# A change to a kernel

A Trainium2 kernel in raw Bass. Each change is traced through the code before it is run; then its result is given, and at the end why.

## The inputs

The reference program's inputs, by name, type and shape:

~~~text
x: float32 [8, 512, 256]
condB_tauraws: float32 [8]
cond_256: float32 [8, 64]
condB_bn2: float32 [8]
cond_1024: float32 [8, 256]
itok_B_0_2: int32 [8]
L0_cond_tau_ctx: float32 []
L0_cond_Wg: float32 [256, 512]
L0_cond_bg: float32 [256]
L0_cond_Wn1: float32 [64, 256]
L0_cond_bn1: float32 [64]
L0_cond_Wsoma: float32 [256, 256]
L0_cond_bsoma: float32 [256]
L0_cond_Wtemp: float32 [256, 256]
L0_cond_btemp: float32 [256]
L0_cond_Wout: float32 [256, 256]
L0_cond_gamma: float32 [256]
L0_cond_beta: float32 [256]
L1_cond_expert_wi: float32 [4, 256, 1024]
L1_cond_expert_wo: float32 [4, 1024, 256]
L1_cond_share_wi: float32 [3, 256, 1024]
L1_cond_share_wo: float32 [3, 1024, 256]
L1_cond_gate_vecs: float32 [3, 4]
L1_cond_gate_w1: float32 [1024, 256]
L1_cond_gate_w2: float32 [256, 4]
~~~

## The kernel

This version passes the check below. Parts that the changes do not touch are left out, as marked.

~~~python
from contextlib import ExitStack
import numpy as np
import concourse.bass as bass
from concourse import mybir
ALU = mybir.AluOpType
ACT = mybir.ActivationFunctionType
F32 = mybir.dt.float32
F32R = mybir.dt.float32r
I32 = mybir.dt.int32
AX_X = mybir.AxisListType.X
P = 128
B, T, E = 8, 512, 256
CT = E // P
D = 8
# ... lines 15 to 26 left out
NU = 4
TT = T // P
LN_EPS = 1e-5
W_N1, W_N2, W_GATE, W_SOMA, W_TEMP, W_OUT, W_ALL = np.cumsum(
    [0, CT * P, P, 2 * CT * E, CT * E, CT * E, CT * E]).tolist()
W_PARTS = (slice(0, W_GATE), slice(W_GATE, W_SOMA), slice(W_SOMA, W_ALL))
(C_BG, C_BSOMA, C_BTEMP, C_GAMMA, C_BETA, C_BN1, C_BN2, C_BLEND, C_TAU, C_GV, C_ALL) = np.cumsum(
    [0, CT, CT, CT, CT, CT, 1, 1, CT * D, D + 1, TYPES * NE]).tolist()
PLAN_TENSOR = {
    0.5: ["mod_hidden"], 1.5: ["soma"], 2.5: ["mod", "gate_hidden"], 4.5: ["wgate"],
    24.5: ["tgate"], 27.5: ["out"], 31.5: ["turn"],
}
PLAN_SCALAR = {
    1: ["mod_hidden"], 2: ["soma"], 3: ["mod"], 4: ["gate_exp"], 5: ["wgate"],
    23.5: ["temp_hi"], 25: ["tgate"], 26: ["sg_hi"], 29: ["ln_sqrt"], 32.5: ["turn"], 34: ["x2_hi"],
    36: ["next_x_hi"], 38.5: ["next_ctx_hi"],
}
PLAN_VECTOR = {
    0.5: ["gate_part"], 1.5: ["mod_hidden_lo"], 3.5: ["gate_logits"],
    4.5: ["gate_soft", "mix1", "mix2"], 5.5: ["mix3"], 6: ["gated"], 6.5: ["mix0"],
    24: ["temp_lo"], 25.5: ["sg"], 26: ["sg_lo"], 28.5: ["ln_stats"], 29.5: ["ln_norm"], 33: ["x2"], 34.5: ["x2_lo"],
    36.5: ["next_x_lo"], 37: ["next_ctx_scan"], 39: ["next_ctx_lo"],
}
for _d in range(D):
    PLAN_VECTOR[7.5 + 2 * _d] = [f"ema_in{_d}"]
    PLAN_VECTOR[8.5 + 2 * _d] = [f"ema_out{_d}"]
PLAN_SYNC = {
    3: ["mod"], 4: ["modb0", "modb1"], 8: ["store"], 10: ["modb2"], 14: ["modb3"], 33: ["next_x"],
}
PLANS = {"sync": PLAN_SYNC, "tensor": PLAN_TENSOR, "scalar": PLAN_SCALAR, "vector": PLAN_VECTOR, "gpsimd": {}}
# ... lines 57 to 71 stand in the diff
MIX_ORDER = (1, 2, 3, 0)
HALF = T // 2
FINAL_OWN = P
AUX_BANKS = {"mod_hidden": (0,), "mod": (1,), "gate_hidden": (0,)}
GATING = {"gate_hidden", "gate_logits", "gate_exp", "gate_part", "gate_soft",
          "mix0", "mix1", "mix2", "mix3", "store"}
def later(count):
    return not isinstance(count, int) or count > 0
def final(f):
    return isinstance(f, int) and f == B - 1
class Period:
    def __init__(self, n, f, n_parity, f_parity, aux_before, plans=PLANS):
        self.n, self.f, self.n_parity, self.f_parity, self.plans = n, f, n_parity, f_parity, plans
        orders = ([], [])
        for slot in sorted(plans["tensor"]):
# ... lines 87 to 92 stand in the diff
            if (self.f if name in GATING else self.n) is not None:
                yield name
def build(nc, x, w_ctx, params, types_row, types_all, shared_wi, shared_wo, expert_wi, expert_wo,
          gate_w1, gate_w2, out):
    mod_scratch = nc.dram_tensor("mod_scratch", [D, T], F32, kind="Internal").ap()
    with ExitStack() as ctx:
        def sb(name, shape, dt=F32):
            return ctx.enter_context(nc.sbuf_tensor(name, shape, dt))
        def sem(name):
            return ctx.enter_context(nc.semaphore(name))
# ... lines 103 to 105 left out
        raw_wo = sb("raw_wo", [P, 2, UT * E])
        wi_hi = sb("wi_hi", [P, 2, CT * UF], F32R)
        wi_lo = sb("wi_lo", [P, 2, CT * UF], F32R)
        wo_hi = sb("wo_hi", [P, 2, UT * E], F32R)
        wo_lo = sb("wo_lo", [P, 2, UT * E], F32R)
# ... lines 111 to 114 left out
        gw1 = sb("gw1", [P, 8, E])
        par = sb("par", [P, C_ALL])
        types_sb = sb("types_sb", [1, B], I32)
        types_b = sb("types_b", [P, B], I32)
        types_f = sb("types_f", [P, B])
        y = sb("y", [P, 5, CT, T])
        x2 = sb("x2", [P, 2, CT, T])
        x2_hi = sb("x2_hi", [P, 2, CT, T], F32R)
        x2_lo = sb("x2_lo", [P, 2, CT, T], F32R)
# ... lines 124 to 130 left out
        soma = sb("soma", [P, CT, T])
        gates = sb("gates", [P, CT, T])
        trace = sb("trace", [P, CT, T])
        modh = sb("modh", [P, T])
        modh_hi = sb("modh_hi", [P, T], F32R)
        modh_lo = sb("modh_lo", [P, T], F32R)
        mod = sb("mod", [D, T])
        modb = sb("modb", [P, 2, 2, T])
        normed = sb("normed", [P, TT, E])
# ... lines 140 to 146 left out
        wab = sb("wab", [P, 2, B])
        picks = sb("picks", [P, TYPES, B])
        wa_now = sb("wa_now", [P, 2])
        gpart = sb("gpart", [P, E])
        gw2 = sb("gw2", [P, 4, E])
# ... lines 152 to 165 left out
        ps_up = [ctx.enter_context(nc.psum_tensor(f"ps_up{i}", [P, T], F32)) for i in range(NU)]
        ps_down = [ctx.enter_context(nc.psum_tensor(f"ps_down{i}", [P, T], F32)) for i in range(CT)]
        ps_aux = [ctx.enter_context(nc.psum_tensor(f"ps_aux{i}", [P, T], F32)) for i in range(2)]
# ... lines 169 to 191 left out
        aux_ready = sems("aux_ready", 2)
# ... lines 193 to 201 left out
        modh_hi_ready = sem("modh_hi_ready")
# ... lines 203 to 241 left out
        warm = sem("warm")
        open_hidden = sem("open_hidden")
        open_modh = sem("open_modh")
# ... lines 245 to 257 left out
        open_temp = sem("open_temp")
        open_temp_hi = sem("open_temp_hi")
        open_temp_split = sem("open_temp_split")
        open_tgate = sem("open_tgate")
        open_tsig = sem("open_tsig")
        open_sg = sem("open_sg")
        open_sg_hi = sem("open_sg_hi")
# ... lines 265 to 271 stand in the diff
        open_std = sem("open_std")
        open_rstd = sem("open_rstd")
        open_normed = sem("open_normed")
        open_turn = sem("open_turn")
        open_base = sem("open_base")
        open_x2_hi = sem("open_x2_hi")
        open_x2_split = sem("open_x2_split")
# ... lines 279 to 283 left out
        open_modulation = y[:, 1:5, :, :]
        diag = gw1[:, :, :].rearrange("p k e -> p (k e)")
        open_traces = [trace[:, :, :], temporal[:, :, :], x2[:, 0, :, :], x2[:, 1, :, :], ctxt[:, :, :],
                       y[:, 0, :, :]]
        final_gates = normed[:, :, :].rearrange("p t e -> p (t e)")
        def half(h):
            return slice(h * HALF, (h + 1) * HALF)
# ... lines 291 to 298 stand in the diff
                        beside(s, k, p)
            def run(b, parity, p, last):
                for k in range(SLOTS):
                    for s in p.steps(eng, k):
                        beside(s, k, p)
# ... lines 304 to 321 stand in the diff
                   "gpsimd": nc.gpsimd}
        def unit_of(b, u):
            if u >= UNITS:
                b, u = b + 1, u - UNITS
            return b, u, b * UNITS + u, u % 2
        @block.sync
        def _(sp):
# ... lines 329 to 339 left out
            def source(shared, experts, b, u):
# ... lines 341 to 343 left out
                if (ffn, half) == (NS, 0) and shared is shared_wi:
                    at = b if isinstance(b, int) else bass.ds(b, 1)
                    cell = types_sb[0:1, b:b + 1] if isinstance(b, int) else types_sb[0:1, at]
# ... lines 347 to 349 left out
            def load_x(m):
                if later(m * 2):
                    sp.wait_ge(x2_ready, m * 2)
                row = x[m] if isinstance(m, int) else x[bass.ds(m, 1)].rearrange("o p f -> (o p) f")
                sp.dma_start(xt[:, :, :].rearrange("p c t -> p (c t)"), row).then_inc(x_loaded, 16)
            def mixture(b, k, parity, last):
                m = k // 4
                if k % 4 == 0 and not (last and m + 3 >= UNITS):
                    load_wi(b, m + 3)
                if k % 4 == 1 and not (last and m + 3 >= UNITS):
                    load_wo(b, m + 3)
            def beside(step, k, p):
# ... lines 362 to 364 left out
                elif step == "mod":
                    sp.wait_ge(mod_ready, n + 1)
                    sp.dma_start(mod_scratch, mod[:, :]).then_inc(mod_stored, 16)
# ... lines 368 to 375 left out
                elif step == "store" and final(f):
                    for c in range(CT):
# ... lines 378 to 380 left out
                        sp.dma_start(out[f][:, c * T:(c + 1) * T], x2[:, p.f_parity, c, :]).then_inc(last_stored[c], 16)
                elif step == "store":
                    sp.wait_ge(mixed, f * 8 + 8)
                    row = out[f] if isinstance(f, int) else out[bass.ds(f, 1)].rearrange("o p f -> (o p) f")
                    sp.dma_start(row, x2[:, p.f_parity, :, :].rearrange("p c t -> p (c t)")).then_inc(out_stored, 16)
# ... lines 386 to 396 left out
            sp.dma_start(mod_scratch, mod[:, :]).then_inc(mod_stored, 16)
# ... lines 398 to 404 left out
            sp.dma_start(y[:, 1, :, :].rearrange("p c t -> p (c t)"), x[1]).then_inc(open_x1, 16)
# ... lines 406 to 412 left out
            for _ in drive("sync", mixture, beside):
                pass
            sp.wait_ge(out_stored, (B - 1) * 16)
# ... lines 416 to 418 left out
        def _(pe):
            def product(ps, w_hi, w_lo, x_hi, x_lo, start, stop):
                pe.matmul(ps, w_hi, x_hi, start=start, stop=False)
                pe.matmul(ps, w_hi, x_lo, start=False, stop=False)
                return pe.matmul(ps, w_lo, x_hi, start=False, stop=stop)
            def up(b, k, parity, tokens=slice(0, T), done=True):
# ... lines 425 to 430 left out
                for c in range(CT):
                    at = slice(c * UF + j * P, c * UF + (j + 1) * P)
                    mm = product(ps, wi_hi[:, u % 2, at], wi_lo[:, u % 2, at], x2_hi[:, parity, c, tokens],
                                 x2_lo[:, parity, c, tokens], c == 0, c == CT - 1)
                if done:
                    mm.then_inc(up_done, 1)
            def down(b, k):
# ... lines 438 to 442 left out
                for c in range(CT):
                    at = slice(j * E + c * P, j * E + (c + 1) * P)
                    if k % TPF == 0 and ffn == 0 and later(b * 2):
                        pe.wait_ge(experts_ready, b * 2 - (1 - c))
                    if k % TPF == 0 and ffn > 0:
                        pe.wait_ge(y_ready, b * 8 + (2 * ffn - 1 + c))
                    mm = product(ps_down[c][:, :], wo_hi[:, u % 2, at], wo_lo[:, u % 2, at], hid_hi[:, k % NU, :],
# ... lines 450 to 455 stand in the diff
                    up(b + 1, k + LAG - SLOTS, 1 - parity)
                down(b, k)
            def modulation(ps):
                at = slice(W_N2, W_N2 + P)
                pe.matmul(ps, wc_hi[:, at], modh_hi[:, :], start=True, stop=False)
                return pe.matmul(ps, wc_hi[0:H1, at], modh_lo[0:H1, :], start=False, stop=True)
            def project(p, stage, terms):
                for m in range(CT):
                    if later(p.aux[m][stage]):
                        pe.wait_ge(aux_free[m], p.aux[m][stage])
                    for i, (w, xh, xl) in enumerate(terms):
                        at = slice(w + m * P, w + (m + 1) * P)
                        mm = product(ps_aux[m][:, :], wc_hi[:, at], wc_lo[:, at], xh, xl, i == 0, i == len(terms) - 1)
                    mm.then_inc(aux_ready[m], 1)
            def beside(step, k, p):
# ... lines 471 to 479 stand in the diff
                    if later(p.aux[0]["mod_hidden"]):
                        pe.wait_ge(aux_free[0], p.aux[0]["mod_hidden"])
                    for c in range(CT):
                        at = slice(W_N1 + c * P, W_N1 + (c + 1) * P)
                        mm = product(ps_aux[0][:, :], wc_hi[:, at], wc_lo[:, at], xg_hi[:, c, :], xg_lo[:, c, :],
                                     c == 0, c == CT - 1)
                    mm.then_inc(aux_ready[0], 1)
                elif step == "mod":
                    pe.wait_ge(modh_split, n + 1)
                    if later(p.aux[1]["mod"]):
                        pe.wait_ge(aux_free[1], p.aux[1]["mod"])
                    modulation(ps_aux[1][:, :]).then_inc(aux_ready[1], 1)
                elif step == "wgate":
                    pe.wait_ge(ctx_split, n + 1)
                    project(p, "wgate", x_terms(W_GATE) + c_terms(W_GATE + CT * E))
# ... lines 495 to 497 left out
                elif step == "out":
                    pe.wait_ge(sg_split, n)
                    for t in range(TT):
                        bank = t // 2
                        if t % 2 == 0:
                            if later(p.aux[bank]["out"]):
                                pe.wait_ge(aux_free[bank], p.aux[bank]["out"])
                        for c in range(CT):
                            tok = slice(t * P, (t + 1) * P)
                            at = slice(W_OUT + c * E, W_OUT + (c + 1) * E)
                            mm = product(ps_aux[bank][:, (t % 2) * E:(t % 2 + 1) * E], xg_hi[:, c, tok],
                                         xg_lo[:, c, tok], wc_hi[:, at], wc_lo[:, at], c == 0, c == CT - 1)
                        if t % 2 == 1:
                            mm.then_inc(aux_ready[bank], 1)
                elif step == "turn":
                    pe.wait_ge(normed_ready, n)
                    for c in range(CT):
                        if later(p.aux[c]["turn"]):
                            pe.wait_ge(aux_free[c], p.aux[c]["turn"])
                        for t in range(TT):
                            mm = pe.transpose(ps_aux[c][:, t * P:(t + 1) * P], normed[:, t, c * P:(c + 1) * P], ident[:, :])
                        mm.then_inc(aux_ready[c], 1)
                elif step == "gate_hidden":
                    pe.wait_ge(gate_part, f * 8 + 8)
                    if later(p.aux[0]["gate_hidden"]):
                        pe.wait_ge(aux_free[0], p.aux[0]["gate_hidden"])
                    pe.matmul(ps_aux[0][:, 0:E], ones[:, :], gpart[:, :], start=True, stop=True).then_inc(aux_ready[0], 1)
            def context(ps, w, xh, xl, start, stop, m=0):
                at = slice(w + m * P, w + (m + 1) * P)
                return product(ps, wc_hi[:, at], wc_lo[:, at], xh, xl, start, stop)
# ... lines 528 to 533 stand in the diff
                pe.wait_ge(wc_ready[0], 1)
                pe.wait_ge(x_ready, 1)
                for c in range(CT):
                    mm = context(ps_up[0][:, :], W_N1 + c * P, xg_hi[:, c, :], xg_lo[:, c, :], c == 0, c == CT - 1)
                mm.then_inc(open_hidden, 1)
                pe.wait_ge(wc_ready[1], 1)
                for m in range(CT):
                    for c in range(CT):
                        context(ps_aux[m][:, :], W_GATE + c * E, xg_hi[:, c, :], xg_lo[:, c, :], c == 0, False, m)
# ... lines 543 to 545 left out
                for m in range(CT):
                    for c in range(CT):
                        mm = context(ps_aux[m][:, :], W_GATE + (CT + c) * E, ct_hi[:, c, :], ct_lo[:, c, :], False,
                                     c == CT - 1, m)
                    mm.then_inc(open_wgate, 1)
                pe.wait_ge(open_select, OPEN_SPREAD)
                pe.wait_ge(mod_ready, 1)
                for d in range(OPEN_SPREAD):
                    pe.matmul(ps_up[d][:, :], select[:, d, :], mod[:, :], start=True, stop=True).then_inc(open_spread, 1)
                pe.wait_ge(wc_ready[2], 1)
                for m in range(CT):
                    for c in range(CT):
                        mm = context(ps_up[2 + m][:, :], W_SOMA + c * E, xg_hi[:, c, :], xg_lo[:, c, :], c == 0,
                                     c == CT - 1, m)
                    mm.then_inc(open_soma, 1)
                for d in range(D - 1):
                    for c in range(CT):
                        at = d * CT + c
                        pe.wait_ge(open_diag, at + 1)
                        pe.wait_ge(open_trace, at + 1)
                        pe.matmul(ps_down[c][:, :], diag[:, at * P:(at + 1) * P],
                                  open_traces[d % len(open_traces)][:, c, :], start=(d == 0), stop=(d == D - 2))\
                            .then_inc(open_sum, 1)
                for m in range(CT):
                    for c in range(CT):
                        pe.wait_ge(open_temp_split, c + 1)
# ... lines 572 to 577 stand in the diff
                    for t in range(2):
                        for c in range(CT):
                            tok = slice((2 * h + t) * P, (2 * h + t + 1) * P)
                            at = slice(W_OUT + c * E, W_OUT + (c + 1) * E)
                            mm = product(ps_up[h][:, t * E:(t + 1) * E], xg_hi[:, c, tok], xg_lo[:, c, tok],
# ... lines 583 to 595 stand in the diff
                        for t in range(2):
                            mm = pe.transpose(ps_up[2 + h][:, c * HALF + t * P:c * HALF + (t + 1) * P],
                                              normed[:, 2 * h + t, c * P:(c + 1) * P], ident[:, :])
                    mm.then_inc(open_turn, 1)
                fill("x2")
            opening()
# ... lines 602 to 607 left out
            fill("gate", ps_aux[1])
            for _ in way:
                pass
            fill("mix", ps_aux[1])
            pe.wait_ge(experts_ready, B * 2)
            for at, i in enumerate(MIX_ORDER):
                pe.wait_ge(final_diag, at + 1)
                mm = pe.matmul(ps_aux[1][:, FINAL_OWN:T], final_gates[:, i * P:(i + 1) * P],
                               y[:, y_at(i, (B - 1) % 2), 1, FINAL_OWN:T], start=(at == 0), stop=(at == 3))
            mm.then_inc(final_sum, 1)
        @block.scalar
        def _(act):
            def hi(out_ap, in_ap):
                return act.activation(out_ap, in_ap, ACT.Copy)
            def both(t):
                return t[:, :, :].rearrange("p c t -> p (c t)")
            def wi_round(b, u):
# ... lines 625 to 628 left out
                hi(wi_hi[:, buf, :], raw_wi[:, buf, :]).then_inc(wi_hi_ready, 1)
            def wo_round(b, u):
# ... lines 631 to 634 left out
                hi(wo_hi[:, buf, :], raw_wo[:, buf, :]).then_inc(wo_hi_ready, 1)
# ... lines 636 to 640 left out
            def read_out(b, ffn, parity):
# ... lines 642 to 646 left out
                for c in range(CT):
                    scale = wa_now[:, 0:1] if ffn == NS else 1.0
                    act.activation(y[:, y_at((ffn + 1) % (NS + 1), parity), c, :], ps_down[c][:, :], ACT.Copy, scale=scale)\
                        .then_inc(y_ready, 1)
            def mixture(b, k, parity, last):
# ... lines 652 to 655 left out
                elif not last:
                    relu(b + 1, k + LAG - SLOTS)
                m = k // 4
                if k % 4 == 0 and not (last and m + 1 >= UNITS):
                    wo_round(b, m + 1)
                if k % 4 == 2 and not (last and m + 2 >= UNITS):
                    wi_round(b, m + 2)
            def beside(step, k, p):
                n, f = p.n, p.f
                if step in ("x_hi", "next_x_hi"):
                    m = n + (step == "next_x_hi")
                    act.wait_ge(x_loaded, m * 16 + 16)
                    hi(both(xg_hi), both(xt)).then_inc(x_hi_ready, 1)
                elif step in ("ctx_hi", "next_ctx_hi"):
                    m = n + (step == "next_ctx_hi")
                    act.wait_ge(ctx_ready, m * 2 + 2)
                    hi(both(ct_hi), both(ctxt)).then_inc(ctx_hi_ready, 1)
                elif step == "soma":
                    for c in range(CT):
                        act.wait_ge(aux_ready[c], p.aux[c]["soma"] + 1)
                        act.activation(soma[:, c, :], ps_aux[c][:, :], ACT.Gelu, bias=col(C_BSOMA, c))\
                            .then_inc(aux_free[c], 1)
                elif step == "mod_hidden":
                    act.wait_ge(aux_ready[0], p.aux[0]["mod_hidden"] + 1)
                    act.activation(modh[:, :], ps_aux[0][:, :], ACT.Gelu, bias=col(C_BN1)).then_inc(aux_free[0], 1)
                    act.wait_ge(aux_free[0], p.aux[0]["mod_hidden"] + 1)
                    hi(modh_hi[:, :], modh[:, :]).then_inc(modh_hi_ready, 1)
                elif step == "mod":
                    act.wait_ge(aux_ready[1], p.aux[1]["mod"] + 1)
                    act.activation(mod[:, :], ps_aux[1][0:D, :], ACT.Sigmoid, bias=par[0:D, C_BN2:C_BN2 + 1])\
                        .then_inc(aux_free[1], 1)
                    act.wait_ge(aux_free[1], p.aux[1]["mod"] + 1)
                    act.nop().then_inc(mod_ready, 1)
                elif step in ("wgate", "tgate"):
                    bias = {"wgate": C_BG, "tgate": C_BTEMP}[step]
                    for c in range(CT):
                        act.wait_ge(aux_ready[c], p.aux[c][step] + 1)
                        act.activation(gates[:, c, :], ps_aux[c][:, :], ACT.Sigmoid, bias=col(bias, c))\
                            .then_inc(aux_free[c], 1)
                elif step == "temp_hi":
                    act.wait_ge(ema_sum, (n - 1) * (2 * D) + 2 * D)
                    hi(both(ct_hi), both(temporal)).then_inc(temp_hi_ready, 1)
                elif step == "sg_hi":
                    act.wait_ge(sg_ready, (n - 1) * 2 + 2)
                    hi(both(xg_hi), both(gates)).then_inc(sg_hi_ready, 1)
                elif step == "ln_sqrt":
                    act.wait_ge(meanvar_ready, n)
                    act.activation(std[:, :], meanvar[:, :, 1], ACT.Sqrt, bias=eps[:, :]).then_inc(std_ready, 1)
                elif step == "turn":
                    if later((n - 1) * 16):
                        act.wait_ge(out_stored, (n - 1) * 16)
                    for c in range(CT):
                        act.wait_ge(aux_ready[c], p.aux[c]["turn"] + 1)
                        act.activation(x2[:, p.n_parity, c, :], ps_aux[c][:, :], ACT.Identity, bias=col(C_BETA, c),
                                       scale=col(C_GAMMA, c)).then_inc(aux_free[c], 1)
                elif step == "x2_hi":
                    act.wait_ge(x2_ready, n * 2 + 2)
                    hi(both(x2_hi[:, p.n_parity, :, :]), both(x2[:, p.n_parity, :, :])).then_inc(x2_hi_ready, 1)
                elif step == "gate_exp":
                    act.wait_ge(gate_max, f + 1)
                    act.activation(gsig[:, :], logits[:, :], ACT.Sigmoid, bias=gmax[:, :]).then_inc(gate_sig, 1)
            def fetch_table(function):
                act.activation(warmth[:, :], eps[:, :], function).then_inc(warm, 1)
            def opening():
# ... lines 720 to 722 left out
                for c in range(CT):
                    act.activation(blend_w[:, c, :], par[:, C_BLEND + c * D:C_BLEND + (c + 1) * D], ACT.Exp,
                                   bias=soft[:, c:c + 1], accum_out=soft[:, 2 + c:3 + c]).then_inc(alpha_exp, 1)
                for t in range(TYPES):
                    act.activation(pairs[:, t, :], par[:, C_GV + t * NE:C_GV + (t + 1) * NE], ACT.Exp,
                                   bias=soft[:, 4 + t:5 + t], scale=10.0, accum_out=soft[:, 7 + t:8 + t])\
                        .then_inc(alpha_exp, 1)
                act.wait_ge(x_loaded, 16)
                hi(both(xg_hi), both(xt)).then_inc(x_hi_ready, 1)
                for i in range(2):
                    act.wait_ge(wc_loaded[i], 16)
                    hi(wc_hi[:, W_PARTS[i]], raw_wc[:, W_PARTS[i]]).then_inc(wc_hi_ready, 1)
                fetch_table(ACT.Gelu)
                act.wait_ge(ctx_ready, CT)
                hi(both(ct_hi), both(ctxt)).then_inc(ctx_hi_ready, 1)
                act.wait_ge(open_hidden, 1)
                act.activation(modh[:, :], ps_up[0][:, :], ACT.Gelu, bias=col(C_BN1)).then_inc(open_modh, 1)
                act.wait_ge(open_modh, 1)
                hi(modh_hi[:, :], modh[:, :]).then_inc(modh_hi_ready, 1)
                act.wait_ge(warm, 1)
                fetch_table(ACT.Sigmoid)
                act.wait_ge(open_mod, 1)
                act.activation(mod[:, :], ps_up[1][0:D, :], ACT.Sigmoid, bias=par[0:D, C_BN2:C_BN2 + 1])\
                    .then_inc(open_modded, 1)
                act.wait_ge(open_modded, 1)
                act.activation(mod[:, :], mod[:, :], ACT.Copy, bias=0.5).then_inc(mod_ready, 1)
                for c in range(CT):
                    act.wait_ge(open_wgate, c + 1)
                    act.activation(gates[:, c, :], ps_aux[c][:, :], ACT.Sigmoid, bias=col(C_BG, c)).then_inc(open_wsig, 1)
# ... lines 752 to 755 left out
                        at = d * CT + c
                        act.activation(diag[:, at * P:(at + 1) * P], ident[:, :], ACT.Copy, scale=blend_w[:, c, d:d + 1])\
                            .then_inc(open_diag, 1)
                for c in range(CT):
                    act.wait_ge(open_soma, c + 1)
                    act.activation(soma[:, c, :], ps_up[2 + c][:, :], ACT.Gelu, bias=col(C_BSOMA, c))
# ... lines 762 to 771 stand in the diff
                for c in range(CT):
                    act.activation(x2[:, 0, c, :], xt[:, c, :], ACT.Identity, bias=col(C_BETA, c)).then_inc(open_base, 1)
                for c in range(CT):
                    act.wait_ge(open_tgate, c + 1)
                    for h in range(2):
                        act.activation(gates[:, c, half(h)], ps_aux[c][:, half(h)], ACT.Sigmoid, bias=col(C_BTEMP, c))\
                            .then_inc(open_tsig, 1)
                    for h in range(2):
                        act.wait_ge(open_sg, 2 * c + h + 1)
                        hi(xg_hi[:, c, half(h)], gates[:, c, half(h)]).then_inc(open_sg_hi, 1)
                act.wait_ge(warm, 3)
                fetch_table(ACT.Sqrt)
                def x2_round(h):
                    act.wait_ge(x2_ready, h + 1)
                    hi(x2_hi[:, 0, :, half(h)], x2[:, 0, :, half(h)]).then_inc(open_x2_hi, 1)
                for h in range(2):
# ... lines 788 to 795 stand in the diff
            for _ in drive("scalar", mixture, beside):
                pass
            act.wait_ge(gate_soft, B * 6)
            for i in MIX_ORDER:
                act.activation(final_gates[:, i * P:(i + 1) * P], ident[:, :], ACT.Copy, scale=g[:, i:i + 1])\
                    .then_inc(final_diag, 1)
        @block.vector
        def _(dve):
            def lo(out_ap, in_ap, hi_ap):
                return dve.tensor_tensor(out_ap, in_ap, f32(hi_ap), ALU.subtract)
            def both(t):
                return t[:, :, :].rearrange("p c t -> p (c t)")
# ... lines 808 to 811 left out
            def add_expert_b(b, tokens, done, tiles=range(CT)):
                dve.wait_ge(down_done, b * SLOTS + SLOTS)
                dve.wait_ge(y_ready, b * 8 + 8)
                for c in tiles:
                    dve.scalar_tensor_tensor(y[:, 0, c, tokens], ps_down[c][:, tokens], wa_now[:, 1:2], y[:, 0, c, tokens],
                                             ALU.mult, ALU.add).then_inc(done, 1)
            def pick_weights(b):
                if later(b * 2):
                    dve.wait_ge(experts_ready, b * 2)
                source = wab[:, :, b] if isinstance(b, int) else wab[:, :, bass.ds(b, 1)].rearrange("p a o -> p (a o)")
                dve.tensor_copy(wa_now[:, :], source).then_inc(wa_ready, 1)
            def shared_gate_part(b, parity):
                dve.wait_ge(y_ready, b * 8 + 6)
                for i, q in enumerate((2, 3, 4, 5, 6, 7)):
                    first = y[:, y_at(q // 2, parity), q % 2, 0:1]
                    if i == 0:
                        last = dve.tensor_scalar(gpart[:, :], gw1[:, q, :], first, None, ALU.mult)
                    else:
                        dve.wait_ge(gate_part, b * 8 + i)
                        last = dve.scalar_tensor_tensor(gpart[:, :], gw1[:, q, :], first, gpart[:, :], ALU.mult, ALU.add)
                    last.then_inc(gate_part, 1)
            def mixture(b, k, parity, last):
                if k == 0 and not (isinstance(b, int) and b == 0):
# ... lines 835 to 837 left out
                elif not last:
# ... lines 839 to 843 left out
            def mix(f, parity, i):
# ... lines 845 to 847 left out
                for c in range(CT):
                    if at:
                        dve.wait_ge(mixed, f * 8 + (2 * at - 1 + c))
                    dve.scalar_tensor_tensor(x2[:, parity, c, :], y[:, y_at(i, parity), c, :], g[:, i:i + 1], x2[:, parity, c, :],
                                             ALU.mult, ALU.add).then_inc(mixed, 1)
            def final_mix(parity):
                dve.wait_ge(gate_soft, (B - 1) * 6 + 6)
                dve.wait_ge(experts_ready, B * 2)
                for at, i in enumerate(MIX_ORDER):
                    for c, tokens in ((0, slice(0, T)), (1, slice(0, FINAL_OWN))):
                        if at:
                            dve.wait_ge(mixed, (B - 1) * 8 + (2 * at - 1 + c))
                        dve.scalar_tensor_tensor(x2[:, parity, c, tokens], y[:, y_at(i, parity), c, tokens], g[:, i:i + 1],
                                                 x2[:, parity, c, tokens], ALU.mult, ALU.add).then_inc(mixed, 1)
                dve.wait_ge(final_sum, 1)
                dve.tensor_tensor(x2[:, parity, 1, FINAL_OWN:T], ps_aux[1][:, FINAL_OWN:T], x2[:, parity, 1, FINAL_OWN:T],
                                  ALU.add).then_inc(final_added, 1)
            def beside(step, k, p):
                n, f = p.n, p.f
                if step in ("x_lo", "next_x_lo"):
                    m = n + (step == "next_x_lo")
                    dve.wait_ge(x_hi_ready, m + 1)
                    lo(both(xg_lo), both(xt), both(xg_hi)).then_inc(x_ready, 1)
                elif step in ("ctx_scan", "next_ctx_scan"):
# ... lines 872 to 876 left out
                elif step in ("ctx_lo", "next_ctx_lo"):
                    m = n + (step == "next_ctx_lo")
                    dve.wait_ge(ctx_hi_ready, m + 1)
                    lo(both(ct_lo), both(ctxt), both(ct_hi)).then_inc(ctx_split, 1)
                elif step == "mod_hidden_lo":
                    dve.wait_ge(modh_hi_ready, n + 1)
                    lo(modh_lo[:, :], modh[:, :], modh_hi[:, :]).then_inc(modh_split, 1)
                elif step == "gated":
                    for c in range(CT):
                        dve.wait_ge(aux_free[c], p.aux[c]["wgate"] + 1)
# ... lines 887 to 901 left out
                elif step.startswith("ema_out"):
# ... lines 903 to 906 left out
                    for c in range(CT):
                        dve.wait_ge(ema_trace, (n - 1) * (2 * D) + (2 * d + 1 + c))
                        if d == 0:
                            last = dve.tensor_scalar(temporal[:, c, :], trace[:, c, :], blend_w[:, c, 0:1], None, ALU.mult)
                        else:
                            last = dve.scalar_tensor_tensor(temporal[:, c, :], trace[:, c, :], blend_w[:, c, d:d + 1],
                                                            temporal[:, c, :], ALU.mult, ALU.add)
                        last.then_inc(ema_sum, 1)
                elif step == "temp_lo":
                    dve.wait_ge(temp_hi_ready, n)
                    lo(both(ct_lo), both(temporal), both(ct_hi)).then_inc(temp_split, 1)
                elif step == "sg":
                    for c in range(CT):
                        dve.wait_ge(aux_free[c], p.aux[c]["tgate"] + 1)
                        dve.tensor_tensor(gates[:, c, :], gates[:, c, :], soma[:, c, :], ALU.mult).then_inc(sg_ready, 1)
                elif step == "sg_lo":
                    dve.wait_ge(sg_hi_ready, n)
                    lo(both(xg_lo), both(gates), both(xg_hi)).then_inc(sg_split, 1)
                elif step == "ln_stats":
                    for t in range(TT):
                        dve.wait_ge(aux_ready[t // 2], p.aux[t // 2]["out"] + 1)
                        dve.bn_stats(stats[:, t, :], ps_aux[t // 2][:, (t % 2) * E:(t % 2 + 1) * E]).then_inc(stats_ready, 1)
                    dve.wait_ge(stats_ready, (n - 1) * TT + TT)
                    dve.memset(std[:, :], 0.0)
                    for t in range(TT):
                        last = dve.bn_aggr(meanvar[:, t, :], stats[:, t, :])
                    last.then_inc(meanvar_ready, 1)
                elif step == "ln_norm":
# ... lines 935 to 937 left out
                    for t in range(TT):
                        last = dve.tensor_scalar(normed[:, t, :], ps_aux[t // 2][:, (t % 2) * E:(t % 2 + 1) * E],
                                                 meanvar[:, t, 0:1], rstd[:, t:t + 1], ALU.subtract, ALU.mult)
                        if t % 2 == 1:
                            last.then_inc(aux_free[t // 2], 1)
                    dve.wait_ge(aux_free[1], p.aux[1]["out"] + 1)
                    dve.nop().then_inc(normed_ready, 1)
                elif step == "x2":
                    for c in range(CT):
                        dve.wait_ge(aux_free[c], p.aux[c]["turn"] + 1)
                        dve.tensor_tensor(x2[:, p.n_parity, c, :], x2[:, p.n_parity, c, :], xt[:, c, :], ALU.add)\
                            .then_inc(x2_ready, 1)
                elif step == "x2_lo":
                    dve.wait_ge(x2_hi_ready, n)
                    lo(both(x2_lo[:, p.n_parity, :, :]), both(x2[:, p.n_parity, :, :]),
                       both(x2_hi[:, p.n_parity, :, :])).then_inc(x2_split, 1)
# ... lines 954 to 962 left out
                elif step == "gate_logits":
                    if final(f):
                        add_expert_b(f, slice(1, T), experts_ready, [0])
                    dve.wait_ge(aux_ready[0], p.aux[0]["gate_hidden"] + 1)
                    for i in range(4):
                        if i:
                            dve.wait_ge(gate_logit, f * 4 + i)
                        dve.scalar_tensor_tensor(gpart[:, :], ps_aux[0][:, 0:E], 0.0, gw2[:, i, :], ALU.max, ALU.mult,
# ... lines 971 to 992 left out
                elif step in ("mix0", "mix1", "mix2", "mix3"):
                    mix(f, p.f_parity, int(step[-1]))
# ... lines 995 to 1056 left out
            def open_scan(d):
                of_pool = d not in OPEN_VECTOR_INPUTS
                before = sum((e in OPEN_VECTOR_INPUTS) != of_pool for e in range(d))
                buf = open_traces[d % len(open_traces)]
                for c in range(CT):
                    if of_pool:
                        dve.wait_ge(open_in_pool, before * CT + c + 1)
                    else:
                        dve.wait_ge(open_in_dve, before * CT + c + 1)
                    dve.tensor_tensor_scan(buf[:, c, :], alpha[:, d:d + 1].broadcast_to([P, T]), buf[:, c, :], 0.0,
                                           ALU.mult, ALU.add).then_inc(open_trace, 1)
            def open_norm_in(h):
                dve.wait_ge(open_out, h + 1)
                for t in range(2):
                    dve.bn_stats(stats[:, 2 * h + t, :], ps_up[h][:, t * E:(t + 1) * E]).then_inc(open_stats, 1)
                for t in range(2):
                    dve.wait_ge(open_stats, 2 * h + t + 1)
                    last = dve.bn_aggr(meanvar[:, 2 * h + t, :], stats[:, 2 * h + t, :])
                last.then_inc(open_meanvar, 1)
            def open_norm_out(h):
# ... lines 1077 to 1080 left out
                for t in range(2):
                    at = 2 * h + t
                    last = dve.tensor_scalar(normed[:, at, :], ps_up[h][:, t * E:(t + 1) * E], meanvar[:, at, 0:1],
                                             rstd[:, at:at + 1], ALU.subtract, ALU.mult)
                last.then_inc(open_normed, 1)
            def open_residual(h):
                dve.wait_ge(open_base, CT)
                dve.wait_ge(open_turn, h + 1)
                for c in range(CT):
                    last = dve.scalar_tensor_tensor(x2[:, 0, c, half(h)], ps_up[2 + h][:, c * HALF:(c + 1) * HALF],
                                                    col(C_GAMMA, c), x2[:, 0, c, half(h)], ALU.mult, ALU.add)
                last.then_inc(x2_ready, 1)
            def open_x2_lo(h):
                dve.wait_ge(open_x2_hi, h + 1)
                return lo(x2_lo[:, 0, :, half(h)], x2[:, 0, :, half(h)], x2_hi[:, 0, :, half(h)])
            def opening():
# ... lines 1097 to 1102 left out
                lo(both(xg_lo), both(xt), both(xg_hi)).then_inc(x_ready, 1)
# ... lines 1104 to 1112 left out
                lo(both(ct_lo), both(ctxt), both(ct_hi)).then_inc(ctx_split, 1)
# ... lines 1114 to 1117 left out
                dve.wait_ge(modh_hi_ready, 1)
                lo(modh_lo[:, :], modh[:, :], modh_hi[:, :]).then_inc(modh_split, 1)
# ... lines 1120 to 1131 left out
                for c in range(CT):
# ... lines 1133 to 1135 left out
                    dve.scalar_tensor_tensor(total[:, c, :], total[:, c, :], blend_w[:, c, D - 1:D], ps_down[c][:, :],
# ... lines 1137 to 1140 left out
                for c in range(CT):
                    for h in range(2):
                        dve.wait_ge(open_tsig, 2 * c + h + 1)
                        dve.tensor_tensor(gates[:, c, half(h)], gates[:, c, half(h)], soma[:, c, half(h)], ALU.mult)\
# ... lines 1145 to 1163 left out
            add_expert_b(B - 1, slice(0, 1), first_token)
            for _ in way:
                pass
        @block.gpsimd
        def _(pool):
            def wi_rest(b, u):
                b, u, count, buf = unit_of(b, u)
                pool.wait_ge(wi_hi_ready, count + 1)
                pool.tensor_tensor(wi_lo[:, buf, :], raw_wi[:, buf, :], f32(wi_hi[:, buf, :]), ALU.subtract)\
                    .then_inc(wi_ready, 1)
            def wo_rest(b, u):
                b, u, count, buf = unit_of(b, u)
                pool.wait_ge(wo_hi_ready, count + 1)
                pool.tensor_tensor(wo_lo[:, buf, :], raw_wo[:, buf, :], f32(wo_hi[:, buf, :]), ALU.subtract)\
                    .then_inc(wo_ready, 1)
            def mixture(b, k, parity, last):
                m = k // 4
                if k % 4 == 0 and not (last and m + 1 >= UNITS):
                    wo_rest(b, m + 1)
                if k % 4 == 2 and not (last and m + 2 >= UNITS):
                    wi_rest(b, m + 2)
# ... lines 1185 to 1191 left out
            def opening():
                pool.wait_ge(wc_hi_last, 1)
                pool.tensor_tensor(wc_lo[:, W_PARTS[2]], raw_wc[:, W_PARTS[2]], f32(wc_hi[:, W_PARTS[2]]), ALU.subtract)\
                    .then_inc(wc_ready[2], 1)
                pool.wait_ge(gated_ready, CT)
                for d in range(D):
# ... lines 1198 to 1208 stand in the diff
def kernel(**inputs):
    import concourse.bacc as bacc
    from concourse.bass_utils import run_bass_kernel_spmd
    a = {k: np.asarray(v) for k, v in inputs.items()}
    def rows(w):
        k, n = w.shape[0] // P, w.shape[1]
# ... lines 1215 to 1234 left out
    def wo_units(w):
        return w.reshape(-1, 2, UT, P, E).transpose(0, 1, 3, 2, 4).reshape(-1, 2, P, UT * E)
    sent = {
        "x": np.concatenate([a["x"].reshape(B, T, CT, P).transpose(0, 3, 2, 1).reshape(B, P, CT * T),
# ... lines 1239 to 1241 left out
        "types_row": a["itok_B_0_2"].reshape(1, B),
# ... lines 1243 to 1256 left out
    args.append(nc.dram_tensor("out_t", (B, P, CT * T), F32, kind="ExternalOutput").ap())
# ... lines 1258 to 1260 left out
    return np.ascontiguousarray(got.reshape(B, P, CT, T).transpose(0, 3, 2, 1).reshape(B, T, E))
~~~

## The check

Each version is built for the chip and then run in the instruction-level simulator with its race detector on. The run must end, and the outputs must be finite and agree with the reference within bounds. A version can fail by a data race, a semaphore race, a deadlock, NaN or inf, wrong values, a read of memory that it has not written, or a refusal by the build. The simulator fills memory that was never written with NaN and refuses most reads of bytes that still belong to an earlier tile.

## Change 1, to the kernel above

~~~diff
--- before.py
+++ after.py
@@ -57,15 +57,14 @@
 def from_slot(plan, first, head):
     return {**head, **{k: names for k, names in plan.items() if k >= first}}
 FIRST_PLANS = {
-    "sync": from_slot(PLAN_SYNC, 8, {5: ["mod"], 6: ["modb0", "modb1"]}),
-    "tensor": from_slot(PLAN_TENSOR, 8, {0: ["soma"], 2.5: ["mod_hidden"], 4.5: ["mod"], 5.5: ["wgate"]}),
-    "scalar": from_slot(PLAN_SCALAR, 8, {0.5: ["x_hi"], 1.5: ["soma", "ctx_hi"], 3: ["mod_hidden"], 5: ["mod"],
-                                         6: ["wgate"]}),
-    "vector": from_slot(PLAN_VECTOR, 7.5, {0.5: ["ctx_scan", "x_lo"], 2: ["ctx_lo"], 3.5: ["mod_hidden_lo"],
-                                           7: ["gated"]}),
+    "sync": from_slot(PLAN_SYNC, 8, {4: ["mod"], 5: ["modb0", "modb1"]}),
+    "tensor": from_slot(PLAN_TENSOR, 8, {3.5: ["mod"], 4.5: ["wgate"]}),
+    "scalar": from_slot(PLAN_SCALAR, 8, {0.5: ["x_hi"], 1.5: ["ctx_hi"], 4: ["mod"], 5: ["wgate"]}),
+    "vector": from_slot(PLAN_VECTOR, 7.5, {0.5: ["ctx_scan", "mod_hidden_lo", "x_lo"], 2: ["ctx_lo"],
+                                           6: ["gated"]}),
     "gpsimd": {},
 }
-FILLERS = {"x": 10, "out": 9, "normed1": 2, "x2": 7, "gate": 5, "mix": 20}
+FILLERS = {"x": 10, "out": 3, "normed1": 2, "x2": 7, "gate": 5, "mix": 20}
 OPEN_SPREAD = 2
 OPEN_VECTOR_INPUTS = {0: 0, 1: 1, 4: 3, 6: 5}
 GATE_PART_SLOT = 33
@@ -87,6 +86,7 @@
             for name in self.steps("tensor", slot):
                 for m in AUX_BANKS.get(name, (0, 1)):
                     orders[m].append(name)
+        self.uses = [len(order) for order in orders]
         self.aux = [{name: aux_before[m] + i for i, name in enumerate(order)} for m, order in enumerate(orders)]
     def steps(self, engine, slot):
         for name in self.plans[engine].get(slot, ()):
@@ -265,7 +265,9 @@
         open_sg_split = sem("open_sg_split")
         open_x1 = sem("open_x1")
         open_x1_hi = sem("open_x1_hi")
+        open_soma1 = sem("open_soma1")
         open_x1_split = sem("open_x1_split")
+        open_x1_done = sem("open_x1_done")
         open_out = sem("open_out")
         open_stats = sem("open_stats")
         open_meanvar = sem("open_meanvar")
@@ -291,8 +293,6 @@
         def col(c, i=0):
             return par[:, c + i:c + i + 1]
         def drive(eng, mixture, beside):
-            ctx_uses, gating_uses = (6, 6), (1, 0)
-            both_uses = [ctx_uses[m] + gating_uses[m] for m in range(2)]
             def alone(p, slots):
                 for k in slots:
                     for s in [*p.steps(eng, k), *p.steps(eng, k + 0.5)]:
@@ -304,18 +304,19 @@
                     mixture(b, k, parity, last)
                     for s in p.steps(eng, k + 0.5):
                         beside(s, k, p)
-            run(0, 0, Period(1, None, 1, None, (0, 0), FIRST_PLANS), False)
-            pairs_of_batches = (B - 2) // 2
-            with ENGINES[eng].Fori(0, pairs_of_batches) as i:
+            first = Period(1, None, 1, None, (0, 0), FIRST_PLANS)
+            run(0, 0, first, False)
+            uses = Period(2, 0, 0, 0, (0, 0)).uses
+            with ENGINES[eng].Fori(0, (B - 2) // 2) as i:
                 for j in range(2):
                     b = i * 2 + (1 + j)
                     p = Period(i * 2 + (2 + j), i * 2 + j, j % 2, j % 2,
-                               [i * (2 * both_uses[m]) + (ctx_uses[m] + j * both_uses[m]) for m in range(2)])
+                               [i * (2 * uses[m]) + (first.uses[m] + j * uses[m]) for m in range(2)])
                     run(b, (1 + j) % 2, p, False)
-            before = [ctx_uses[m] + (B - 2) * both_uses[m] for m in range(2)]
-            after = [before[m] + gating_uses[m] for m in range(2)]
-            run(B - 1, 1, Period(None, B - 2, None, 0, before), True)
+            last = Period(None, B - 2, None, 0, [first.uses[m] + (B - 2) * uses[m] for m in range(2)])
+            run(B - 1, 1, last, True)
             yield "mixture ends"
+            after = [first.uses[m] + (B - 2) * uses[m] + last.uses[m] for m in range(2)]
             alone(Period(None, B - 1, None, 1, after), range(SLOTS))
         block = ctx.enter_context(nc.Block())
         ENGINES = {"sync": nc.sync, "tensor": nc.tensor, "scalar": nc.scalar, "vector": nc.vector,
@@ -450,6 +451,9 @@
                                  hid_lo[:, k % NU, :], k % TPF == 0, k % TPF == TPF - 1)
                 mm.then_inc(down_done, 1)
             def mixture(b, k, parity, last):
+                if isinstance(b, int) and b == 0 and k == 0:
+                    pe.wait_ge(open_modh, 2)
+                    pe.wait_ge(open_soma1, CT)
                 if k + LAG < SLOTS:
                     up(b, k + LAG, parity)
                 elif not last:
@@ -471,9 +475,7 @@
                 n, f = p.n, p.f
                 x_terms = lambda w: [(w + c * E, xg_hi[:, c, :], xg_lo[:, c, :]) for c in range(CT)]
                 c_terms = lambda w: [(w + c * E, ct_hi[:, c, :], ct_lo[:, c, :]) for c in range(CT)]
-                if step == "soma" and p.plans is FIRST_PLANS:
-                    pass
-                elif step == "soma":
+                if step == "soma":
                     project(p, "soma", x_terms(W_SOMA))
                 elif step == "mod_hidden":
                     pe.wait_ge(x_ready, n + 1)
@@ -528,6 +530,13 @@
             def fill(place, bank=ps_down[0]):
                 for _ in range(FILLERS[place]):
                     pe.matmul(bank[:, 0:P], ones[:, :], ones[:, :], start=True, stop=True)
+            def next_x_terms(bank, w, m):
+                pe.wait_ge(open_x1_split, 1)
+                pe.wait_ge(open_tsig, 2 + 2 * m)
+                stride = P if w == W_N1 else E
+                for c in range(CT):
+                    mm = context(bank[:, :], w + c * stride, x2_hi[:, 1, c, :], x2_lo[:, 1, c, :], c == 0, c == CT - 1, m)
+                return mm
             def opening():
                 pe.wait_ge(consts_ready, 1)
                 fill("x")
@@ -572,6 +581,7 @@
                         mm = context(ps_aux[m][:, :], W_TEMP + c * E, ct_hi[:, c, :], ct_lo[:, c, :], c == 0,
                                      c == CT - 1, m)
                     mm.then_inc(open_tgate, 1)
+                next_x_terms(ps_aux[0], W_SOMA, 0).then_inc(open_x1_done, 1)
                 fill("out")
                 for h in range(2):
                     pe.wait_ge(open_sg_split, 3 + h)
@@ -583,13 +593,11 @@
                                          wc_hi[:, at], wc_lo[:, at], c == 0, c == CT - 1)
                     mm.then_inc(open_out, 1)
                 pe.wait_ge(ident_loaded, 16)
-                pe.wait_ge(open_x1_split, 1)
                 for h in range(2):
-                    for c in range(CT):
-                        mm = context(ps_aux[h][:, :], W_SOMA + c * E, x2_hi[:, 1, c, :], x2_lo[:, 1, c, :], c == 0,
-                                     c == CT - 1, h)
-                    mm.then_inc(aux_ready[h], 1)
-                    if h == 1:
+                    if h == 0:
+                        next_x_terms(ps_aux[1], W_SOMA, 1).then_inc(open_x1_done, 1)
+                    else:
+                        next_x_terms(ps_down[1], W_N1, 0).then_inc(open_x1_done, 1)
                         fill("normed1")
                     pe.wait_ge(open_normed, h + 1)
                     for c in range(CT):
@@ -762,10 +770,10 @@
                 act.wait_ge(warm, 2)
                 fetch_table(ACT.Sigmoid)
                 wi_round(0, 0)
+                act.wait_ge(open_x1, 16)
+                hi(both(x2_hi[:, 1, :, :]), both(y[:, 1, :, :])).then_inc(open_x1_hi, 1)
                 wo_round(0, 0)
                 wi_round(0, 1)
-                act.wait_ge(open_x1, 16)
-                hi(both(x2_hi[:, 1, :, :]), both(y[:, 1, :, :])).then_inc(open_x1_hi, 1)
                 for c in range(CT):
                     act.wait_ge(open_temp, c + 1)
                     hi(ct_hi[:, c, :], open_traces[(D - 1) % len(open_traces)][:, c, :]).then_inc(open_temp_hi, 1)
@@ -788,8 +796,16 @@
                     act.wait_ge(open_meanvar, h + 1)
                     act.activation(std[:, 2 * h:2 * h + 2], meanvar[:, 2 * h:2 * h + 2, 1], ACT.Sqrt, bias=eps[:, :])\
                         .then_inc(open_std, 1)
+                act.wait_ge(warm, 4)
+                fetch_table(ACT.Gelu)
                 x2_round(0)
                 x2_round(1)
+                act.wait_ge(open_x1_done, 3)
+                act.activation(modh[:, :], ps_down[1][:, :], ACT.Gelu, bias=col(C_BN1)).then_inc(open_modh, 1)
+                act.wait_ge(open_modh, 2)
+                hi(modh_hi[:, :], modh[:, :]).then_inc(modh_hi_ready, 1)
+                for c in range(CT):
+                    act.activation(soma[:, c, :], ps_aux[c][:, :], ACT.Gelu, bias=col(C_BSOMA, c)).then_inc(open_soma1, 1)
             opening()
             relu(0, 0)
             relu(0, 1)
@@ -1198,11 +1214,11 @@
                     if d not in OPEN_VECTOR_INPUTS:
                         open_input(d)
                 wi_rest(0, 0)
-                wo_rest(0, 0)
-                wi_rest(0, 1)
                 pool.wait_ge(open_x1_hi, 1)
                 pool.tensor_tensor(x2_lo[:, 1, :, :], y[:, 1, :, :], f32(x2_hi[:, 1, :, :]), ALU.subtract)\
                     .then_inc(open_x1_split, 1)
+                wo_rest(0, 0)
+                wi_rest(0, 1)
             opening()
             for _ in drive("gpsimd", mixture, None):
                 pass
~~~

### Trace

1. Hunks in order.
 - FIRST_PLANS: drops tensor/scalar `soma` and `mod_hidden`; `mod`, `wgate`, `gated` and the sync steps come earlier. FILLERS "out" 9→3.
 - Period gains `uses`; `drive` takes its aux counts from it.
 - New semaphores `open_soma1`, `open_x1_done`.
 - PE mixture waits `open_modh` 2 and `open_soma1` CT at b=0, k=0.
 - PE opening: `next_x_terms` writes ps_aux[0], ps_aux[1] and ps_down[1] from x2_hi/x2_lo[:,1].
 - ACT: x1 hi ahead of `wo_round(0, 0)`; a Gelu fetch; modh, modh_hi and soma of batch 1 in the opening.
 - Pool: x2_lo[:,1] ahead of `wo_rest(0, 0)`.

2. Aux counts. FIRST tensor slots are 3.5 mod, 4.5 wgate, 24.5 tgate, 27.5 out, 31.5 turn. Bank 0: wgate 0, tgate 1, out 2, turn 3, so uses 4. Bank 1: mod 0, wgate 1, tgate 2, out 3, turn 4, so uses 5. A full period on bank 0 has mod_hidden, soma, gate_hidden, wgate, tgate, out, turn = 7; on bank 1 it is 6. These match the old (6+1, 6+0).
 First trip, i=0, j=0: base (4, 5). j=1: (11, 11). i=1, j=0: (18, 17). i=2, j=1: 2·14+4+7=39 and 2·12+5+6=35. Last: 4+6·7=46 and 5+36=41, with uses (1, 0); after: 47, 41. The opening's new products increment `open_x1_done` and its new activations `open_modh`/`open_soma1`, never aux_ready or aux_free, so the counters start at 0 as the indices assume.

3. First use of ps_aux in the mixture. `later(0)` is false for bank 1 `mod` and bank 0 `wgate`, so no aux_free wait guards the ACT soma reads. Could PE overwrite batch 1's soma sums? PE reaches slots 3.5 and 4.5 only after mixture(0, 0), which holds `pe.wait_ge(open_soma1, CT)`; both soma activations increment it. The same place waits `open_modh` 2, ahead of `down(0, 0)`, which rewrites ps_down[1]. Both reads are covered.

4. The three opening products as writers. ps_aux[0] held tgate sums; `pe.wait_ge(open_tsig, 2 + 2 * m)` with m=0 is 2, meaning both halves of c=0 have been read. With m=1 it is 4, both halves of c=1. ps_down[1] held the trace sums that DVE reads in the `total` operation. PE has already waited `open_temp_split` 2 for the tgate products; that split subtracts ct_hi, which ACT makes after `open_temp`. The line that increments `open_temp` is left out, but a hi copy of `total`'s result has to follow the operation. The weight offsets are W_SOMA + c·E + m·P and W_N1 + c·P, identical to the older products.

5. Deadlock through the reordering? `next_x_terms(ps_aux[0], …)` waits `open_x1_split`. Pool reaches it after `wi_rest(0, 0)` and `open_x1_hi`; ACT reaches that after `wi_round(0, 0)` and `open_x1`. ACT's temp copies already stood behind `open_x1`, so the x[1] DMA cannot depend on temp or tgate. The sync lines before that DMA are left out; nothing printed ties it to wo_round. `open_tsig` 2 needs only `open_tgate` 1, which PE has already issued. ACT then waits `open_sg`, from DVE on gates and soma, without PE. `open_tsig` 4 follows. On ACT, `open_x1_done` 3 comes after x2_round(1), which needs turn h=1; PE issues the third product just before that turn, with no ACT result beyond open_meanvar's chain. No cycle appears.

6. ACT rewrites modh and modh_hi. Earlier readers on other engines: DVE's first modh_lo, and PE's modulation of modh_hi. ACT waited `open_mod` for mod 0, which is PE's modulation; that reads modh_lo, hence after DVE's read. The PE wait for modh_split there lies in left-out lines, but the product needs it. The new hi waits `open_modh` 2 and makes modh_hi_ready 2; DVE `mod_hidden_lo` at n=1 waits exactly 2 and makes modh_split 2; PE `mod` waits 2. At n=2 the waits are 3, fed by slot 1. The sequence is continuous.

7. soma is rewritten while batch 0 may still read it? DVE's `gates * soma` in the opening increments open_sg; ACT waited it up to 2·1+1+1=4 before its Sqrt table. Done. Batch 1's readers in `sg` wait aux_free of tgate, incremented by later ACT instructions; the skill page on PSUM calls the ScalarE queue strict FIFO, and the tgate activation follows soma by the whole of slots 0–25, with PE's open_soma1 wait also in its chain. That gives completion outright.

8. Removed block and its wait: FIRST `mod_hidden` held `pe.wait_ge(x_ready, n + 1)`. Now wgate at n=1 reads xg_hi and xg_lo with only `ctx_split` 2. Is xg_lo ready? DVE issues x_lo in slot 0.5 and ctx_lo in slot 2. ctx_split comes from ctx_lo, a later instruction of the same engine. Issue alone would not suffice; the Trainium skill, in the Vector engine page, says the next op does not start until the pipeline empties, yet warns that this drain is no visibility fence for a following read. Here the gap holds mixture(0, 1) work and a wait on `ctx_hi_ready` 2, and the signal is ctx_lo's own completion, with VectorE a strict FIFO. Printed code relies on that too: one `last.then_inc` covers four bn_aggr outputs. xg_hi is covered by x_lo's own wait on x_hi_ready 2. So x_lo has finished when ctx_split reaches 2.

9. WAR on xg and ct at batch 1: ACT's x_hi in slot 0.5 follows `open_x1_done` 3, which PE issues after both `out` halves; matmuls complete in order. DVE's xg_lo write follows x_hi_ready 2. ct_hi and ct_lo were last read by tgate products, which ACT waited on.

10. Slots. ACT `mod` at 4 needs PE 3.5, which needs DVE 0.5 and mixture 3. Sync at 4 waits mod_ready 2, from ACT slot 4, and only then loads unit 4; units up to 3 are already requested at k=0 and 1. PE wgate 4.5, ACT 5, DVE gated 6 match the steady plan. ACT ctx_hi at 1.5 needs ctx_scan, first in DVE's 0.5. Forward order holds.

11. warm: fetches printed are Gelu 1, Sigmoid 2, Sigmoid 3, Sqrt 4; the new wait 4 then passes, and the fetch makes 5. Operands: ACT reads PSUM and writes SBUF; Pool touches only SBUF. Two semaphores join a list whose full count is left out. x2_hi[:,1] and x2_lo[:,1] are written whole before `open_x1_split`, and y[:,1] is next rewritten by batch 0's read-outs, after PE has left its opening.

12. Weighing: no fault was met. The riskiest access is wgate's read of xg_lo without x_ready, closed by `lo(both(ct_lo), both(ctxt), both(ct_hi)).then_inc(ctx_split, 1)` behind x_lo on DVE. Next is the unguarded first use of ps_aux, closed by `pe.wait_ge(open_soma1, CT)`. The forecast is a pass, with some doubt left for the unseen sync lines and race detection.

Verdict before the run: it passes the check (chance of passing: 83 in 100).

### Result

The version passed the check.

## Why change 1 passed

A near version deadlocked:

~~~text
DeadlockException: Deadlock detected!
simulate(): machine quiescent with 34 timeline(s) still parked — deadlock:
  core 0 I-1404: parked on SemWait { wait: SyncWait { sync_type: semaphore, id: 131, ant_name: Some("aux_free0"), wait_mode: sem_ge_reg, wait_value: None, wait_reg: Some("PE_tmp_1401") }, receive_overhead_ns: 29 }
  core 0 I-182: parked on SemWait { wait: SyncWait { sync_type: semaphore, id: 143, ant_name: Some("mod_ready"), wait_mode: sem_ge_reg, wait_value: None, wait_reg: Some("SP_tmp_179") }, receive_overhead_ns: 0 }
[cut]
~~~

From that version to this one:

~~~diff
--- before.py
+++ after.py
@@ -87,4 +87,5 @@
                 for m in AUX_BANKS.get(name, (0, 1)):
                     orders[m].append(name)
+        self.uses = [len(order) for order in orders]
         self.aux = [{name: aux_before[m] + i for i, name in enumerate(order)} for m, order in enumerate(orders)]
     def steps(self, engine, slot):
@@ -293,6 +294,4 @@
             return par[:, c + i:c + i + 1]
         def drive(eng, mixture, beside):
-            ctx_uses, gating_uses = (6, 6), (1, 0)
-            both_uses = [ctx_uses[m] + gating_uses[m] for m in range(2)]
             def alone(p, slots):
                 for k in slots:
@@ -306,16 +305,17 @@
                     for s in p.steps(eng, k + 0.5):
                         beside(s, k, p)
-            run(0, 0, Period(1, None, 1, None, (0, 0), FIRST_PLANS), False)
-            pairs_of_batches = (B - 2) // 2
-            with ENGINES[eng].Fori(0, pairs_of_batches) as i:
+            first = Period(1, None, 1, None, (0, 0), FIRST_PLANS)
+            run(0, 0, first, False)
+            uses = Period(2, 0, 0, 0, (0, 0)).uses
+            with ENGINES[eng].Fori(0, (B - 2) // 2) as i:
                 for j in range(2):
                     b = i * 2 + (1 + j)
                     p = Period(i * 2 + (2 + j), i * 2 + j, j % 2, j % 2,
-                               [i * (2 * both_uses[m]) + (ctx_uses[m] + j * both_uses[m]) for m in range(2)])
+                               [i * (2 * uses[m]) + (first.uses[m] + j * uses[m]) for m in range(2)])
                     run(b, (1 + j) % 2, p, False)
-            before = [ctx_uses[m] + (B - 2) * both_uses[m] for m in range(2)]
-            after = [before[m] + gating_uses[m] for m in range(2)]
-            run(B - 1, 1, Period(None, B - 2, None, 0, before), True)
+            last = Period(None, B - 2, None, 0, [first.uses[m] + (B - 2) * uses[m] for m in range(2)])
+            run(B - 1, 1, last, True)
             yield "mixture ends"
+            after = [first.uses[m] + (B - 2) * uses[m] + last.uses[m] for m in range(2)]
             alone(Period(None, B - 1, None, 1, after), range(SLOTS))
         block = ctx.enter_context(nc.Block())
~~~

The easiest break is the aux wait indices after FIRST_PLANS loses `soma` and `mod_hidden`. The printed plans now give the first period 4 uses of bank 0 (wgate, tgate, out, turn) and 5 of bank 1 (mod added). Each wait `pe.wait_ge(aux_free[0], p.aux[0]["mod_hidden"])` names the frees that must already have happened, so the base has to equal that number.

`self.uses = [len(order) for order in orders]` with `first.uses[m] + j * uses[m]` takes the base from the plan: (4, 5) on the first loop trip, and a full period of (7, 6).

The near version kept `ctx_uses, gating_uses = (6, 6), (1, 0)`. On its first loop trip PE's mod_hidden would wait for 6 frees of bank 0 where only 4 can come, since later frees need PE itself. The message shows a wait on `aux_free0` by a register, `PE_tmp_1401`, which fits a wait inside the Fori. The SP wait on `mod_ready` is likely the consequence: no mod product, so no increment. The message prints no values.

The old (6, 6) was right in the passing kernel, whose first plan had six uses of each bank. The rule is from the code: a count of frees must match the frees that the plan issues.

The trace in hindsight. The forecast was right. Step 2 decided it: first uses 4 and 5, full period 7 and 6, bases (4, 5), (11, 11), (18, 17), (39, 35), then 46 and 41, after 47 and 41; all recount correctly. Step 12 ranks the xg_lo read as riskiest, while the near run broke on the counts that step 2 had closed.

Steps 4, 5, 6 and 11 lean partly on left-out lines (the increment of `open_temp`, the sync opening, PE's wait for modh_split, the semaphore total). The pass settles the last and, for the simulator, the sync order. Step 8's order of x_lo before ctx_split passed the race detector; no chip run is shown.

To carry over. When a first period's plan loses steps that use a shared bank, recount the frees that the period gives and compare them with the base of every later wait on that bank, hard-coded totals included.
